# A change to a kernel

A Trainium2 kernel in raw Bass. Each change is traced through the code before it is run; then its result is given, and at the end why.

## The inputs

The reference program's inputs, by name, type and shape:

~~~text
x: float32 [3125, 128]
src: int32 [50000]
dst: int32 [50000]
edge_type_64: int32 [50000]
edge_weight1: float32 [50000, 1]
L0_gnn_W_in: float32 [128, 64]
L0_gnn_b_in: float32 [64]
L0_gnn_W_out: float32 [64, 128]
L0_gnn_b_out: float32 [128]
L1_gnn_weight: float32 [16, 128, 128]
L1_gnn_w_comp: float32 [64, 16]
L1_gnn_h_bias: float32 [128]
L1_gnn_loop_weight: float32 [128, 128]
~~~

## The kernel

This version passes the check below. Parts that the changes do not touch are left out, as marked.

~~~python
from contextlib import ExitStack
import numpy as np
import concourse.bass as bass
from concourse import mybir
F32 = mybir.dt.float32
BF16 = mybir.dt.bfloat16
I32 = mybir.dt.int32
I16 = mybir.dt.int16
U16 = mybir.dt.uint16
ALU = mybir.AluOpType
ACT = mybir.ActivationFunctionType
AX = mybir.AxisListType
ds = bass.ds
P = 128
N = 3125
E = 50000
FEAT = 128
HID = 64
BASES = 16
TYPES = 64
LAYERS = 3
EPS = 1e-5
NG = -(-N // P)
NPAD = NG * P
NT = -(-E // P)
TAIL = E - (NT - 1) * P
TC = -(-NT // P)
WIN = 16
WPG = P // WIN
NW = NG * WPG
HI = P // WIN
LO = NPAD // HI
S = NT + NW - 1
U = 10
TURNS = S // U
HALF = S // 2
RING = 4
FAR = 60000
CCH = 8
CHALF = CCH * P // 2
CBUF = 4
GCH = 16
GRING = 2 * GCH
BATCH = 5
NB = NG // BATCH
PC0 = 11
CT_TURNS = -(-NT // CCH)
H_TURNS = -(-NG // 4)
PART = 3 * HID
AT = 320
SLOT = 256
def tiles_view(flat, c0, c1):
    return flat[c0 * P * P:c1 * P * P].rearrange("(c t e) -> t c e", t=P, e=P)
def build(nc, x, src, dst, etype, norm, W_in, b_in, W_out, b_out, weight, w_comp, h_bias, loop_w, out):
    assert TURNS * U == S
    ctx = ExitStack()
    with ctx:
        def sb(name, shape, dt):
            return ctx.enter_context(nc.sbuf_tensor(name, shape, dt))
        def sem(name):
            return ctx.enter_context(nc.semaphore(name))
        coef_dram = nc.dram_tensor("coef_dram", (P, CT_TURNS * CCH * BASES), F32, kind="Internal").ap()
        h2_dram = nc.dram_tensor("h2_dram", (NPAD, FEAT), F32, kind="Internal").ap()
        CT = sb("CT", [P, NG, NPAD], BF16)
        u0 = sb("u0", [P, NG, PART], BF16)
        ohbuf = sb("ohbuf", [P, U * (P + LO)], BF16)
        acc = sb("acc", [P, NG, HID], F32)
        stage = sb("stage", [P, RING, LO], BF16)
        keyP = sb("keyP", [P, S], F32)
        loP = sb("loP", [P, S], F32)
        dlP = sb("dlP", [P, S], F32)
        src_col = sb("src_col", [P, NT], I32)
        iota16 = sb("iota16", [P, LO], I16)
        ident = sb("ident", [P, P], F32)
# ... lines 75 to 77 left out
        small = sb("small", [P, 8, NG], F32)
# ... lines 79 to 92 left out
        cbuf = cbuf.rearrange("p (b e) -> p b e", b=CBUF)
        ps = ctx.enter_context(nc.psum_tensor("ps", [P, 8, 512], F32))
        psf = ps[:, :, :].rearrange("p b n -> p (b n)")
        late = CT[:, :, :].rearrange("p g n -> p (g n)").bitcast(F32)
        at = [0]
        def carve(n):
            at[0] += n
            assert at[0] <= late.shape[1]
            return late[:, at[0] - n:at[0]]
# ... lines 102 to 127 left out
        x_sb = carve(NG * FEAT).rearrange("p (g f) -> p g f", g=NG)
        hT = carve(2 * 4 * P).rearrange("p (b n) -> p b n", b=2)
        stats = carve(NG * 6).rearrange("p (g k) -> p g k", g=NG)
        mv = carve(NG * 2).rearrange("p (g k) -> p g k", g=NG)
# ... lines 132 to 134 left out
        after = CT[:, :, :].rearrange("p g n -> p (g n)").bitcast(F32)
        at2 = [0]
        def carve2(n):
            at2[0] += n
            assert at2[0] <= after.shape[1]
            return after[:, at2[0] - n:at2[0]]
        coef = carve2(NT * BASES).rearrange("p (t b) -> p t b", b=BASES)
        wrel = carve2(BASES * FEAT).rearrange("p (b o) -> p b o", b=BASES)
        loopw = carve2(FEAT)
        hb = carve2(1)
        wout = carve2(FEAT)[0:HID]
        bout = carve2(FEAT)
        x2 = carve2(NG * FEAT).rearrange("p (g f) -> p g f", g=NG)
        xb = carve2(NG * FEAT).rearrange("p (g f) -> p g f", g=NG)
        h2 = carve2(NG * FEAT).rearrange("p (g f) -> p g f", g=NG)
        relu_out = carve2(NPAD)
        fT = carve2(BATCH * P)[0:HID]
        h2T = carve2(NPAD)
        stats2 = carve2(NG * 6).rearrange("p (g k) -> p g k", g=NG)
        mv2 = carve2(NG * 2).rearrange("p (g k) -> p g k", g=NG)
        gring = carve2(GRING * FEAT).rearrange("p (r f) -> p r f", r=GRING)
        gpair = carve2(U * FEAT).rearrange("p (u f) -> p u f", u=U)
        kpair = carve2(U * WIN * BASES).rearrange("p (u d b) -> p u d b", u=U, b=BASES)
# ... lines 158 to 164 left out
        dve_c = sem("dve_c")
# ... lines 166 to 176 left out
        coef_st = sem("coef_st")
# ... lines 178 to 182 left out
        u_ready = sem("u_ready")
        prop_done = sem("prop_done")
        prop_read = sem("prop_read")
        fin_pe = sem("fin_pe")
        fin_dve = sem("fin_dve")
        fin_act = sem("fin_act")
        fin_pool = sem("fin_pool")
        h2_st = sem("h2_st")
        ld_two = sem("ld_two")
        ld_coef = sem("ld_coef")
        g_in = [sem(f"g_in{i}") for i in range(GRING)]
        gathered = sem("gathered")
        slots2 = sem("slots2")
        pair_in = sem("pair_in")
# ... lines 197 to 204 left out
        def _(sp):
            sp.wait_ge(pool_c, 5)
            full = TC - 1
            rest = NT - 1 - full * P
            for row, flat in ((dst_i, dst), (src_i, src), (norm_f, norm)):
                sp.dma_start(row[:, 0:full, :], tiles_view(flat, 0, full)).then_inc(ld_edge, 16)
                sp.dma_start(row[0:rest, full, :],
                             flat[full * P * P:(NT - 1) * P].rearrange("(t e) -> t e", e=P)).then_inc(ld_edge, 16)
                sp.dma_start(row[rest:rest + 1, full, 0:TAIL],
                             flat[(NT - 1) * P:E].rearrange("(t e) -> t e", t=1)).then_inc(ld_edge, 16)
            sp.dma_start(x_sb[:, 0:NG - 1, :], x[0:(NG - 1) * P].rearrange("(g p) f -> p g f", p=P)).then_inc(ld_x, 16)
            sp.dma_start(x_sb[0:N - (NG - 1) * P, NG - 1, :], x[(NG - 1) * P:N]).then_inc(ld_x, 16)
            sp.dma_start(win_sb[:], W_in).then_inc(ld_par, 16)
            sp.dma_start(bin_sb[:], b_in.unsqueeze(0).broadcast_to([P, HID])).then_inc(ld_par, 16)
            for h in range(2):
                sp.dma_start(wc_sb[h * TYPES:(h + 1) * TYPES, h, :], w_comp).then_inc(ld_par, 16)
            with sp.Fori(0, NG) as g:
                for j in range(WPG):
                    sp.wait_ge(staged, g * WPG + (j + 1))
                    sp.dma_start(CT[WIN * j:WIN * (j + 1), ds(g, 1), :].rearrange("d a (h l) -> d (a h) l", h=HI),
                                 stage[:, j % RING, :]).then_inc(ct_in[j % RING], 16)
            sp.wait_ge(prop_done, LAYERS * NG)
            sp.dma_start(xb[:, 0:NG - 1, :], x[0:(NG - 1) * P].rearrange("(g p) f -> p g f", p=P)).then_inc(ld_two, 16)
            sp.wait_ge(fin_pool, 1)
            sp.dma_start(xb[0:N - (NG - 1) * P, NG - 1, :], x[(NG - 1) * P:N]).then_inc(ld_two, 16)
            sp.dma_start(wout[:], W_out).then_inc(ld_two, 16)
            sp.dma_start(bout[:], b_out.unsqueeze(0).broadcast_to([P, FEAT])).then_inc(ld_two, 16)
            sp.dma_start(loopw[:], loop_w).then_inc(ld_two, 16)
            sp.dma_start(hb[:], h_bias.unsqueeze(1)).then_inc(ld_two, 16)
            sp.dma_start(wrel[:], weight.rearrange("b i o -> i b o")).then_inc(ld_two, 16)
            sp.wait_ge(coef_st, 16 * CT_TURNS)
            sp.dma_start(coef[:], coef_dram[:, 0:NT * BASES]).then_inc(ld_coef, 16)
            for b in range(NB):
                sp.wait_ge(fin_act, 4 * b + 3)
                sp.dma_start(h2_dram[b * BATCH * P:(b + 1) * BATCH * P].rearrange("(g p) f -> p g f", p=P),
                             h2[:, b * BATCH:(b + 1) * BATCH, :]).then_inc(h2_st, 16)
            with sp.Fori(0, NT // GRING) as k:
                for i in range(GRING):
                    sp.wait_ge(g_in[i], (k + 1) * 16)
                    sp.sem_inc(gathered, 1)
            for i in range(NT % GRING):
                sp.wait_ge(g_in[i], 16 * (NT // GRING + 1))
                sp.sem_inc(gathered, 1)
            for b in range(NB):
                sp.wait_ge(ogrp, b + 1)
                lo, hi = b * BATCH, (b + 1) * BATCH
                if b < NB - 1:
                    sp.dma_start(out[lo * P:hi * P].rearrange("(g p) f -> p g f", p=P), h2[:, lo:hi, :]).then_inc(ost, 16)
                else:
                    sp.dma_start(out[lo * P:(hi - 1) * P].rearrange("(g p) f -> p g f", p=P),
                                 h2[:, lo:hi - 1, :]).then_inc(ost, 16)
                    sp.dma_start(out[(hi - 1) * P:N], h2[0:N - (hi - 1) * P, hi - 1, :]).then_inc(ost, 16)
            sp.wait_ge(ost, 16 * (NB + 1))
        @block.gpsimd
        def _(pool):
            pool.memset(dst_i[:, TC - 1, :], FAR).then_inc(pool_c, 1)
            pool.memset(src_i[:, TC - 1, :], 0).then_inc(pool_c, 1)
            pool.memset(norm_f[:, TC - 1, :], 0.0).then_inc(pool_c, 1)
            pool.memset(x_sb[:, NG - 1, :], 0.0).then_inc(pool_c, 1)
            pool.memset(wc_sb[:], 0.0).then_inc(pool_c, 1)
            pool.iota(iota_i[:], pattern=[[1, S]], base=0, channel_multiplier=0).then_inc(pool_c, 1)
# ... lines 266 to 273 left out
            def load_types(turn, b):
                lo = turn * (CCH * P)
                span = slice(lo, lo + CCH * P) if isinstance(turn, int) else ds(lo, CCH * P)
                pool.dma_start(cbuf[:, b, :].bitcast(I32),
                               etype[span].rearrange("(h e) -> h e", h=2).unsqueeze(1)
                               .broadcast_to([2, TYPES, CHALF])).then_inc(et_in[b], 16)
            def type_rows(b, loaded):
                pool.wait_ge(et_in[b], loaded)
                pool.sem_inc(passed, 1)
                pool.tensor_scalar(cbuf[:, b, :], cbuf[:, b, :].bitcast(I32), typ[:, 0:1], None,
                                   ALU.is_equal).then_inc(typed, 1)
            def store_coefs(turn):
                pool.wait_ge(coef_cp, turn + 1)
                at = turn * (CCH * BASES)
                span = slice(at, at + CCH * BASES) if isinstance(turn, int) else ds(at, CCH * BASES)
                pool.dma_start(coef_dram[:, span], coef_out[:]).then_inc(coef_st, 16)
# ... lines 290 to 304 left out
            pool.dma_start(cbuf[0:TYPES, 0, :].bitcast(I32), etype[first_edge:first_edge + CHALF].unsqueeze(0)
                           .broadcast_to([TYPES, CHALF])).then_inc(et_in[0], 16)
            rest = E - first_edge - CHALF
            pool.dma_start(cbuf[TYPES:P, 0, 0:rest].bitcast(I32), etype[first_edge + CHALF:E].unsqueeze(0)
                           .broadcast_to([TYPES, rest])).then_inc(et_in[0], 16)
            type_rows(3, loads)
            store_coefs(last - 3)
            type_rows(0, loads + 32)
            for turn in range(last - 2, last + 1):
                store_coefs(turn)
            pool.wait_ge(prop_done, LAYERS * NG)
            pool.memset(xb[:, NG - 1, :], 0.0).then_inc(fin_pool, 1)
            pool.wait_ge(ld_two, 16 * 7)
            pool.tensor_tensor(xb[:, :, :], xb[:, :, :], bout.unsqueeze(1).broadcast_to([P, NG, FEAT]),
                               ALU.add).then_inc(fin_pool, 1)
            pool.wait_ge(h2_st, 16 * NB)
            def gather(k, half, n, wait):
                if wait:
                    pool.load(reg_t, tab_tile[0:1, ds(k * GCH - GCH, 1)])
                    pool.wait_ge(pair_in, pool.snap(reg_t))
                    pool.sem_inc(passed, 1)
                src_at = ds(k * GCH, n) if not isinstance(k, int) else slice(k * GCH, k * GCH + n)
                pool.tensor_copy(idx_st[:, half, 0:n], src_col[:, src_at]).then_inc(idx_ok, 1)
                pool.wait_ge(idx_ok, k + 1)
                pool.sem_inc(passed, 1)
                for i in range(n):
                    pool.indirect_dma_start(out=gring[:, half * GCH + i, :], out_offset=None, in_=h2_dram,
                                            in_offset=bass.IndirectOffsetOnAxis(ap=idx_st[:, half, i:i + 1], axis=0)
                                            ).then_inc(g_in[half * GCH + i], 16)
            reg_t = pool.alloc_register("tile_pos")
            gather(0, 0, GCH, False)
# ... lines 336 to 341 left out
        def _(dve):
            count = [0]
            def step(ins, wait=True):
                count[0] += 1
                ins.then_inc(dve_c, 1)
                if wait:
                    dve.wait_ge(dve_c, count[0])
# ... lines 349 to 408 left out
                                   None, ALU.mult))
            dve.sem_inc(tables_in, 1)
            dve.wait_ge(ld_x, 32)
            norm_stats(dve, step, x_sb, stats, mv, 0, NG)
            dve.sem_inc(fin_dve, 1)
            dve.wait_ge(act_c, 1)
            norm_scales(dve, step, mv, small, 0, NG)
            dve.sem_inc(fin_dve, 1)
            dve.wait_ge(ld_par, 64)
            for q in range(-(-NG // 4)):
                n = min(4, NG - 4 * q)
                dve.wait_ge(hmul, q + 1)
                dve.tensor_tensor(acc[:, 4 * q:4 * q + n, :],
                                       ps[:, 2 + q % 2, 0:n * HID].rearrange("p (g h) -> p g h", h=HID),
                                       bin_sb[:, :].unsqueeze(1).broadcast_to([P, n, HID]), ALU.add).then_inc(hread, 1)
            dve.wait_ge(hread, H_TURNS)
            dve.sem_inc(setup_over, 1)
            def finish_coefs(c, first=False):
                dve.wait_ge(coef_mm, 1 if first else c + 1)
                if not first:
                    dve.wait_ge(coef_st, c * 16)
                tiles = slice(0, CCH) if first else ds(c * CCH, CCH)
                dve.tensor_tensor(coef_out[:].rearrange("p (t b) -> p t b", b=BASES),
                                  ps[:, 4, 0:CCH * BASES].rearrange("p (t b) -> p t b", b=BASES),
                                  norm_col[:, tiles].unsqueeze(2).broadcast_to([P, CCH, BASES]),
                                  ALU.mult).then_inc(coef_cp, 1)
            def onehots(c, coefs=True):
                first = isinstance(c, int) and c == 0
                for u in range(U):
                    if not first and u % 5 == 0:
                        dve.wait_ge(pairs_done, c * U + (u + 5 - U))
                    s = c * U + u
                    col = slice(s, s + 1) if isinstance(s, int) else ds(s, 1)
                    dve.tensor_scalar(ohA[:, u, :], iota16[:, 0:P], keyP[:, col], None, ALU.is_equal).then_inc(oh_ready, 1)
                    dve.tensor_scalar(ohB[:, u, :], iota16[:], loP[:, col], None, ALU.is_equal).then_inc(oh_ready, 1)
                    if coefs and u == U // 2:
                        finish_coefs(c - 1, isinstance(c, int))
# ... lines 446 to 451 left out
            dve.wait_ge(deg_done, 1)
            deg = ps[:, 7, 0:NG]
            step(dve.tensor_scalar(small[:, 2, :], deg, 1.0, None, ALU.max))
            dve.sem_inc(fin_dve, 1)
            step(dve.tensor_scalar(small[:, 3, :], deg, 0.0, None, ALU.is_gt), False)
            dve.wait_ge(act_c, 2 + NG)
            step(dve.reciprocal(small[:, 4, :], small[:, 4, :]))
            step(dve.tensor_tensor(dis[:], small[:, 4, :], small[:, 3, :], ALU.mult))
            def scaled(k, b):
                return v_tmp[:, k], dis[:, b * BATCH:(b + 1) * BATCH].unsqueeze(2).broadcast_to([P, BATCH, HID])
            def thirds(u, b):
                rows = u[:, b * BATCH:(b + 1) * BATCH, :].rearrange("p g (k h) -> p g k h", k=3)
                v, r = v_tmp[:, 0], v_tmp[:, 1]
                step(dve.tensor_copy(rows[:, :, 0, :], v))
                step(dve.tensor_tensor(r, v, rows[:, :, 0, :], ALU.subtract))
                step(dve.tensor_copy(rows[:, :, 1, :], r))
                step(dve.tensor_tensor(rows[:, :, 2, :], r, rows[:, :, 1, :], ALU.subtract))
                dve.sem_inc(u_ready, 1)
            for b in range(NB):
                v, dis_b = scaled(0, b)
                step(dve.tensor_tensor(v, acc[:, b * BATCH:(b + 1) * BATCH, :], dis_b, ALU.mult))
                thirds(u0, b)
            for layer in range(LAYERS):
                for b in range(NB):
                    got = layer * NB + b
                    dve.wait_ge(prop_done, (got + 1) * BATCH)
                    sums = psf[:, (got % 2) * 1536:(got % 2) * 1536 + BATCH * SLOT].rearrange(
                        "p (g k) -> p g k", k=SLOT)
# ... lines 480 to 488 left out
                    if layer < LAYERS - 1:
                        step(dve.tensor_tensor(v, v, dis_b, ALU.mult))
                        thirds(u1 if layer % 2 == 0 else u0, b)
            dve.wait_ge(dve_c, count[0])
            dve.sem_inc(fin_dve, 1)
            dve.wait_ge(fin_pool, 2)
            for b in range(NB):
                gs = slice(b * BATCH, (b + 1) * BATCH)
                dve.wait_ge(fin_pe, 3 * b + 2)
                step(dve.tensor_tensor(x2[:, gs, :], psf[:, 1024:1024 + BATCH * P].rearrange("p (g f) -> p g f", f=P),
                                       xb[:, gs, :], ALU.add))
                norm_stats(dve, step, x2, stats2, mv2, b * BATCH, (b + 1) * BATCH)
                dve.sem_inc(fin_dve, 1)
                dve.wait_ge(fin_act, 4 * b + 2)
                norm_scales(dve, step, mv2, small, b * BATCH, (b + 1) * BATCH)
                dve.sem_inc(fin_dve, 1)
            dve.wait_ge(ld_coef, 16)
            regs = [dve.alloc_register(f"pair{i}") for i in range(3 * U)]
            iota_w = iota16[:, 0:WIN].unsqueeze(2).broadcast_to([P, WIN, BASES])
            def operands(c, first=False):
                dve.load(regs, tab_dve[0:1, slice(c, c + 1) if isinstance(c, int) else ds(c, 1), :, :]
                         .rearrange("p c k u -> p (c k u)"))
                for u in range(U):
                    if not first and u % 5 == 0:
                        dve.wait_ge(pairs2, c * U + (u + 5 - U))
                    s = c * U + u
                    tile1 = dve.snap(regs[u], min_val=1, max_val=NT)
                    tile = dve.snap(regs[U + u], min_val=0, max_val=NT - 1)
                    slot = dve.snap(regs[2 * U + u], min_val=0, max_val=GRING - 1)
                    dve.wait_ge(gathered, tile1)
                    dve.tensor_copy(gpair[:, u:u + 1, :], gring[:, ds(slot, 1), :]).then_inc(pair_in, 1)
                    col = slice(s, s + 1) if isinstance(s, int) else ds(s, 1)
                    dve.scalar_tensor_tensor(kpair[:, u, :, :], iota_w, dlP[:, col],
                                             coef[:, ds(tile, 1), :].broadcast_to([P, WIN, BASES]),
                                             ALU.is_equal, ALU.mult).then_inc(pair_in, 1)
            operands(0, first=True)
            with dve.Fori(1, TURNS) as c:
                operands(c)
            for b in range(NB):
                gs = slice(b * BATCH, (b + 1) * BATCH)
                dve.wait_ge(tail, b + 1)
                at = (b % 2) * 1024
                dve.tensor_tensor(h2[:, gs, :], x2[:, gs, :],
                                  psf[:, at:at + BATCH * P].rearrange("p (g f) -> p g f", f=P), ALU.add).then_inc(ogrp, 1)
        @block.tensor
        def _(pe):
# ... lines 535 to 580 left out
            def slots(c):
                pe.load(regs, tab_pe[0:1, slice(c, c + 1) if isinstance(c, int) else ds(c, 1), :, :]
                        .rearrange("p c k u -> p (c k u)"))
            def count_pairs(c, b=None, first=False):
                slots(c)
                for u in range(U):
# ... lines 587 to 591 left out
                    pe.matmul(ps[:, ds(slot, 1), 0:LO], ohA[:, u, :], ohB[:, u, :], start=False, stop=True,
                              skip_group_check=True).then_inc(pairs_done, 1)
                    if b is not None and u == U // 2:
                        if not first:
# ... lines 596 to 612 left out
                    last = pe.matmul(ps[:, 7, m:m + 1], CT[:, k, m * P:(m + 1) * P], ones_bf[:, 0:1],
                                     start=(k == 0), stop=(k == NG - 1))
            last.then_inc(deg_done, 1)
            for layer in range(LAYERS):
                u = u0 if layer % 2 == 0 else u1
                pe.wait_ge(u_ready, (layer + 1) * NB)
                for b in range(NB):
                    got = layer * NB + b
                    if got >= 2:
                        pe.wait_ge(prop_read, got - 1)
                    for i in range(BATCH):
                        m = b * BATCH + i
                        at = (got % 2) * 1536 + i * SLOT
                        for k in range(NG):
                            last = pe.matmul(psf[:, at:at + PART], CT[:, k, m * P:(m + 1) * P], u[:, k, :],
                                             start=(k == 0), stop=(k == NG - 1))
                        last.then_inc(prop_done, 1)
            pe.wait_ge(fin_dve, 4)
            pe.wait_ge(ld_two, 16 * 7)
            for b in range(NB):
                for i in range(BATCH):
                    last = pe.transpose(psf[0:HID, i * P:(i + 1) * P], acc[:, b * BATCH + i, :], ident[:])
                last.then_inc(fin_pe, 1)
                pe.wait_ge(fin_act, 4 * b + 1)
                if b:
                    pe.wait_ge(fin_dve, 3 + 2 * b)
                for i in range(BATCH):
                    last = pe.matmul(psf[:, 1024 + i * P:1024 + (i + 1) * P], fT[:, i * P:(i + 1) * P], wout[:],
                                     start=True, stop=True)
                last.then_inc(fin_pe, 1)
                pe.wait_ge(fin_act, 4 * b + 3)
                for i in range(BATCH):
                    last = pe.transpose(psf[:, 2048 + i * P:2048 + (i + 1) * P], h2[:, b * BATCH + i, :], ident[:])
                last.then_inc(fin_pe, 1)
            pe.wait_ge(fin_dve, 4 + 2 * NB)
            pe.wait_ge(fin_act, 4 * NB)
            for r in range(RING):
                pe.matmul(ps[:, r, :], zb, zw, start=True, stop=True).then_inc(slots2, 1)
            greg = [pe.alloc_register(f"grp{i}") for i in range(2)]
            def group_output(g):
                half = g % 2
                pe.wait_ge(zcopied, g * WPG + WPG)
                pe.wait_ge(routed, g + 1)
                bank = ps[:, ds(half + RING, 1), 0:P].rearrange("p a n -> p (a n)")
                for b in range(BASES):
                    rows = zsb[:, ds(half, 1), :, b].rearrange("p a d -> p (a d)")
                    pe.matmul(bank, wrel[:, b, :], rows, start=(b == 0), stop=False)
                pe.matmul(bank, loopw[:], h2T[:, ds(g * P, P)], start=False, stop=True).then_inc(zgrp, 1)
            def sum_pairs(c):
                slots(c)
                for u in range(U):
                    s = c * U + u
                    window1 = pe.snap(regs[u], min_val=1, max_val=NW + 1)
                    slot = pe.snap(regs[U + u], min_val=0, max_val=RING - 1)
                    pe.wait_ge(pair_in, s * 2 + 2)
                    pe.wait_ge(slots2, window1)
                    pe.matmul(ps[:, ds(slot, 1), 0:WIN * BASES], gpair[:, u, :],
                              kpair[:, u, :, :].rearrange("p d b -> p (d b)"), start=False, stop=True,
                              skip_group_check=True).then_inc(pairs2, 1)
            with pe.Fori(0, TURNS) as c:
                sum_pairs(c)
# ... lines 674 to 688 left out
                last.then_inc(tail, 1)
        @block.scalar
        def _(act):
            act.wait_ge(fin_dve, 1)
            act.activation(small[:, 0, :], mv[:, :, 1], ACT.Sqrt).then_inc(act_c, 1)
            act.wait_ge(fin_dve, 2)
            for g in range(NG):
                act.activation(x_sb[:, g, :], x_sb[:, g, :], ACT.Relu, bias=small[:, 1, g:g + 1],
                               scale=small[:, 0, g:g + 1]).then_inc(act_c, 1)
            for q in range(H_TURNS):
                n = min(4, NG - 4 * q)
                act.wait_ge(htrans, q + 1)
                if q >= 2:
                    act.wait_ge(hmul, q - 1)
                act.copy(hT[:, q % 2, 0:n * P], ps[:, q % 2, 0:n * P]).then_inc(hcopied, 1)
            act.wait_ge(tables_in, 3)
            wreg = [act.alloc_register(f"end{i}") for i in range(WPG)]
            def copy_windows(g, first=False):
                act.load(wreg, tab_end[0:1, slice(0, WPG) if first else ds(g * WPG, WPG)])
                for j in range(WPG):
                    act.wait_ge(pairs_done, act.snap(wreg[j], min_val=1, max_val=S))
                    if not (first and j < RING):
                        act.wait_ge(ct_in[j % RING], g * 32 + (16 if j >= RING else 0))
                    act.copy(stage[:, j % RING, :], ps[:, j % RING, 0:LO]).then_inc(staged, 1)
                    act.wait_ge(staged, g * WPG + (j + 1))
                    act.copy(ps[:, j % RING, 0:LO], zeros[:]).then_inc(slots_free, 1)
            copy_windows(0, first=True)
            with act.Fori(1, NG) as g:
                copy_windows(g)
            act.wait_ge(fin_dve, 3)
            act.activation(small[:, 4, :], small[:, 2, :], ACT.Sqrt).then_inc(act_c, 1)
            for b in range(NB):
                act.wait_ge(fin_pe, 3 * b + 1)
                act.mul(fT[:], psf[0:HID, 0:BATCH * P], 1.0 / (LAYERS + 1)).then_inc(fin_act, 1)
                act.wait_ge(fin_dve, 5 + 2 * b)
                gs = slice(b * BATCH, (b + 1) * BATCH)
                act.activation(small[:, 0, gs], mv2[:, gs, 1], ACT.Sqrt).then_inc(fin_act, 1)
                act.wait_ge(fin_dve, 6 + 2 * b)
                for i in range(BATCH):
                    g = b * BATCH + i
                    last = act.activation(h2[:, g, :], x2[:, g, :], ACT.Relu, bias=small[:, 1, g:g + 1],
                                          scale=small[:, 0, g:g + 1])
                    last.then_inc(act_n, 1)
                act.wait_ge(act_n, (b + 1) * BATCH)
                act.sem_inc(fin_act, 1)
                act.wait_ge(fin_pe, 3 * b + 3)
                act.copy(h2T[:, b * BATCH * P:(b + 1) * BATCH * P], psf[:, 2048:2048 + BATCH * P]).then_inc(fin_act, 1)
            act.sem_inc(routed, 2)
            def copy_sums(g, half, wait=True):
                act.load(wreg, tab_end[0:1, ds(g * WPG, WPG) if wait else slice(g * WPG, (g + 1) * WPG)])
                for j in range(WPG):
                    act.wait_ge(pairs2, act.snap(wreg[j], min_val=1, max_val=S))
                    act.copy(zsb[:, half, j * WIN:(j + 1) * WIN, :].rearrange("p d b -> p (d b)"),
                             ps[:, j % RING, 0:WIN * BASES]).then_inc(zcopied, 1)
                    act.wait_ge(zcopied, g * WPG + (j + 1))
                    act.copy(ps[:, j % RING, 0:WIN * BASES], zeros[:, 0:WIN * BASES]).then_inc(slots2, 1)
            def route(g, half):
                act.wait_ge(zgrp, g + 1)
                at = slice(g * P, (g + 1) * P) if isinstance(g, int) else ds(g * P, P)
                act.activation(relu_out[:, at], ps[:, RING + half, 0:P], ACT.Relu, bias=hb[:, 0:1]).then_inc(routed, 1)
            copy_sums(0, 0, False)
            copy_sums(1, 1, False)
# ... lines 751 to 755 left out
            copy_sums(NG - 1, 0, False)
            route(NG - 2, 1)
            route(NG - 1, 0)
def norm_stats(dve, step, rows, stats, mv, lo, hi):
    for g in range(lo, hi):
        step(dve.bn_stats(stats[:, g, :], rows[:, g, :]), g == hi - 1)
    for g in range(lo, hi):
        step(dve.bn_aggr(mv[:, g, :], stats[:, g, :]), g == hi - 1)
    step(dve.tensor_scalar(mv[:, lo:hi, 1], mv[:, lo:hi, 1], EPS, None, ALU.add))
def norm_scales(dve, step, mv, small, lo, hi):
    step(dve.reciprocal(small[:, 0, lo:hi], small[:, 0, lo:hi]))
    step(dve.scalar_tensor_tensor(small[:, 1, lo:hi], mv[:, lo:hi, 0], -1.0, small[:, 0, lo:hi], ALU.mult, ALU.mult))
_ORDER = ("x", "src", "dst", "edge_type_64", "edge_weight1", "L0_gnn_W_in", "L0_gnn_b_in", "L0_gnn_W_out",
          "L0_gnn_b_out", "L1_gnn_weight", "L1_gnn_w_comp", "L1_gnn_h_bias", "L1_gnn_loop_weight")
def kernel(**inputs):
# ... lines 771 to 774 left out
    for name in _ORDER:
# ... lines 776 to 779 left out
        args.append(nc.dram_tensor(name, a.shape, mybir.dt.from_np(a.dtype), kind="ExternalInput").ap())
    out = nc.dram_tensor("out", (N, FEAT), F32, kind="ExternalOutput").ap()
# ... lines 782 to 784 left out
~~~

## The check

Each version is built for the chip and then run in the instruction-level simulator with its race detector on. The run must end, and the outputs must be finite and agree with the reference within bounds. A version can fail by a data race, a semaphore race, a deadlock, NaN or inf, wrong values, a read of memory that it has not written, or a refusal by the build. The simulator fills memory that was never written with NaN and refuses most reads of bytes that still belong to an earlier tile. The race detector takes semaphore waits and drains, with what follows from them, as order. Queue order serves between TensorE's matmuls and transposes, except in the row-tile case below; on another engine it does not order a compute instruction's write after an earlier compute instruction's read, whatever the distance. It also counts as data races, when nothing orders them, two engines on one PSUM bank and 32-partition quadrant, reads included; two matmuls from different row tiles of one tiling mode into one bank and quadrant; and two Pool instructions in which different Q7 cores both read or both write the same 16 partitions, the cores being counted from each operand's start partition. A wait on an engine's compute instruction covers its earlier compute instructions. Most reads of SBUF or PSUM bytes last written under another tensor's name are refused, padding included.

## Change 1, to the kernel above

~~~diff
--- before.py
+++ after.py
@@ -60,14 +60,15 @@
         def sem(name):
             return ctx.enter_context(nc.semaphore(name))
         coef_dram = nc.dram_tensor("coef_dram", (P, CT_TURNS * CCH * BASES), F32, kind="Internal").ap()
+        x2_dram = nc.dram_tensor("x2_dram", (NPAD, FEAT), F32, kind="Internal").ap()
         h2_dram = nc.dram_tensor("h2_dram", (NPAD, FEAT), F32, kind="Internal").ap()
         CT = sb("CT", [P, NG, NPAD], BF16)
         u0 = sb("u0", [P, NG, PART], BF16)
         ohbuf = sb("ohbuf", [P, U * (P + LO)], BF16)
         acc = sb("acc", [P, NG, HID], F32)
         stage = sb("stage", [P, RING, LO], BF16)
-        keyP = sb("keyP", [P, S], F32)
-        loP = sb("loP", [P, S], F32)
+        keys = sb("keys", [P, 2 * S], F32)
+        keyP, loP = keys[:, 0:S], keys[:, S:2 * S]
         dlP = sb("dlP", [P, S], F32)
         src_col = sb("src_col", [P, NT], I32)
         iota16 = sb("iota16", [P, LO], I16)
@@ -93,6 +94,18 @@
         cbuf = cbuf.rearrange("p (b e) -> p b e", b=CBUF)
         ps = ctx.enter_context(nc.psum_tensor("ps", [P, 8, 512], F32))
         psf = ps[:, :, :].rearrange("p b n -> p (b n)")
+        between = ohbuf[:, 0:4 * 2 * BATCH * P].bitcast(F32).rearrange("p (k g f) -> p k g f", k=4, g=BATCH)
+        x2b, h2b = between[:, 0:2], between[:, 2:4]
+        at = [0]
+        def carve_keys(n):
+            at[0] += n
+            assert at[0] <= 2 * S
+            return keys[:, at[0] - n:at[0]]
+        fT = carve_keys((BATCH + 1) // 2 * P)
+        wout2 = carve_keys(2 * FEAT).rearrange("p (h f) -> p h f", h=2)
+        bout = carve_keys(FEAT)
+        stats2 = carve_keys(NG * 6).rearrange("p (g k) -> p g k", g=NG)
+        mv2 = carve_keys(NG * 2).rearrange("p (g k) -> p g k", g=NG)
         late = CT[:, :, :].rearrange("p g n -> p (g n)").bitcast(F32)
         at = [0]
         def carve(n):
@@ -142,16 +155,10 @@
         wrel = carve2(BASES * FEAT).rearrange("p (b o) -> p b o", b=BASES)
         loopw = carve2(FEAT)
         hb = carve2(1)
-        wout = carve2(FEAT)[0:HID]
-        bout = carve2(FEAT)
         x2 = carve2(NG * FEAT).rearrange("p (g f) -> p g f", g=NG)
-        xb = carve2(NG * FEAT).rearrange("p (g f) -> p g f", g=NG)
         h2 = carve2(NG * FEAT).rearrange("p (g f) -> p g f", g=NG)
         relu_out = carve2(NPAD)
-        fT = carve2(BATCH * P)[0:HID]
         h2T = carve2(NPAD)
-        stats2 = carve2(NG * 6).rearrange("p (g k) -> p g k", g=NG)
-        mv2 = carve2(NG * 2).rearrange("p (g k) -> p g k", g=NG)
         gring = carve2(GRING * FEAT).rearrange("p (r f) -> p r f", r=GRING)
         gpair = carve2(U * FEAT).rearrange("p (u f) -> p u f", u=U)
         kpair = carve2(U * WIN * BASES).rearrange("p (u d b) -> p u d b", u=U, b=BASES)
@@ -183,13 +190,31 @@
         u_ready = sem("u_ready")
         prop_done = sem("prop_done")
         prop_read = sem("prop_read")
-        fin_pe = sem("fin_pe")
-        fin_dve = sem("fin_dve")
-        fin_act = sem("fin_act")
-        fin_pool = sem("fin_pool")
-        h2_st = sem("h2_st")
+        norm_made = sem("norm_made")
+        deg_cut = sem("deg_cut")
+        out_zero = sem("out_zero")
+        ld_out = sem("ld_out")
+        x_in = [sem(f"x_in{b}") for b in range(2)]
+        biased = sem("biased")
+        acc_done = sem("acc_done")
+        acc_turned = sem("acc_turned")
+        acc_c = sem("acc_c")
+        acc_copied = sem("acc_copied")
+        out_mm = sem("out_mm")
+        x2_added = sem("x2_added")
+        x2_made = sem("x2_made")
+        std_made = sem("std_made")
+        scales_made = sem("scales_made")
+        h2_made = sem("h2_made")
+        x2_st = [sem(f"x2_st{b}") for b in range(2)]
+        h2_st = [sem(f"h2_st{b}") for b in range(2)]
         ld_two = sem("ld_two")
         ld_coef = sem("ld_coef")
+        ld_coefs = sem("ld_coefs")
+        h2_in = sem("h2_in")
+        x2_in = sem("x2_in")
+        h2_turned = sem("h2_turned")
+        h2_copied = sem("h2_copied")
         g_in = [sem(f"g_in{i}") for i in range(GRING)]
         gathered = sem("gathered")
         slots2 = sem("slots2")
@@ -223,21 +248,46 @@
                     sp.wait_ge(staged, g * WPG + (j + 1))
                     sp.dma_start(CT[WIN * j:WIN * (j + 1), ds(g, 1), :].rearrange("d a (h l) -> d (a h) l", h=HI),
                                  stage[:, j % RING, :]).then_inc(ct_in[j % RING], 16)
-            sp.wait_ge(prop_done, LAYERS * NG)
-            sp.dma_start(xb[:, 0:NG - 1, :], x[0:(NG - 1) * P].rearrange("(g p) f -> p g f", p=P)).then_inc(ld_two, 16)
-            sp.wait_ge(fin_pool, 1)
-            sp.dma_start(xb[0:N - (NG - 1) * P, NG - 1, :], x[(NG - 1) * P:N]).then_inc(ld_two, 16)
-            sp.dma_start(wout[:], W_out).then_inc(ld_two, 16)
-            sp.dma_start(bout[:], b_out.unsqueeze(0).broadcast_to([P, FEAT])).then_inc(ld_two, 16)
-            sp.dma_start(loopw[:], loop_w).then_inc(ld_two, 16)
-            sp.dma_start(hb[:], h_bias.unsqueeze(1)).then_inc(ld_two, 16)
-            sp.dma_start(wrel[:], weight.rearrange("b i o -> i b o")).then_inc(ld_two, 16)
-            sp.wait_ge(coef_st, 16 * CT_TURNS)
-            sp.dma_start(coef[:], coef_dram[:, 0:NT * BASES]).then_inc(ld_coef, 16)
+            sp.wait_ge(prop_done, (LAYERS - 1) * NG)
+            sp.wait_ge(out_zero, 1)
+            for h in range(2):
+                sp.dma_start(wout2[h * HID:(h + 1) * HID, h, :], W_out).then_inc(ld_out, 16)
+            sp.dma_start(bout, b_out.unsqueeze(0).broadcast_to([P, FEAT])).then_inc(ld_out, 16)
+            def batch_rows(t, b):
+                return t[b * BATCH * P:(b + 1) * BATCH * P].rearrange("(g p) f -> p g f", p=P)
+            def load_x(b):
+                if b < NB - 1:
+                    sp.dma_start(x2b[:, b % 2], batch_rows(x, b)).then_inc(x_in[b % 2], 16)
+                else:
+                    sp.dma_start(x2b[:, b % 2, 0:BATCH - 1, :],
+                                 x[b * BATCH * P:(NG - 1) * P].rearrange("(g p) f -> p g f", p=P)).then_inc(x_in[b % 2], 16)
+                    sp.dma_start(x2b[0:N - (NG - 1) * P, b % 2, BATCH - 1, :], x[(NG - 1) * P:N]).then_inc(x_in[b % 2], 16)
+            load_x(0)
+            load_x(1)
             for b in range(NB):
-                sp.wait_ge(fin_act, 4 * b + 3)
-                sp.dma_start(h2_dram[b * BATCH * P:(b + 1) * BATCH * P].rearrange("(g p) f -> p g f", p=P),
-                             h2[:, b * BATCH:(b + 1) * BATCH, :]).then_inc(h2_st, 16)
+                if b == NB - 2:
+                    sp.wait_ge(prop_done, LAYERS * NG)
+                    sp.dma_start(wrel[:], weight.rearrange("b i o -> i b o")).then_inc(ld_two, 16)
+                    sp.dma_start(loopw[:], loop_w).then_inc(ld_two, 16)
+                    sp.dma_start(hb[:], h_bias.unsqueeze(1)).then_inc(ld_two, 16)
+                    sp.wait_ge(coef_st, 16 * CT_TURNS)
+                    sp.dma_start(coef[:, 0:U, :].rearrange("p t b -> p (t b)"),
+                                 coef_dram[:, 0:U * BASES]).then_inc(ld_coef, 16)
+                sp.wait_ge(x2_made, b + 1)
+                sp.dma_start(batch_rows(x2_dram, b), x2b[:, b % 2]).then_inc(x2_st[b % 2], 16)
+                sp.wait_ge(h2_made, (b + 1) * BATCH)
+                sp.dma_start(batch_rows(h2_dram, b), h2b[:, b % 2]).then_inc(h2_st[b % 2], 16)
+                if b + 2 < NB:
+                    sp.wait_ge(x2_st[b % 2], 16 * (b // 2 + 1))
+                    load_x(b + 2)
+            sp.dma_start(coef[:, U:NT, :].rearrange("p t b -> p (t b)"),
+                         coef_dram[:, U * BASES:NT * BASES]).then_inc(ld_coefs, 16)
+            for b in range(2):
+                sp.wait_ge(h2_st[b], 16 * ((NB + 1 - b) // 2))
+            sp.dma_start(h2[:], h2_dram.rearrange("(g p) f -> p g f", p=P)).then_inc(h2_in, 16)
+            for b in range(2):
+                sp.wait_ge(x2_st[b], 16 * ((NB + 1 - b) // 2))
+            sp.dma_start(x2[:], x2_dram.rearrange("(g p) f -> p g f", p=P)).then_inc(x2_in, 16)
             with sp.Fori(0, NT // GRING) as k:
                 for i in range(GRING):
                     sp.wait_ge(g_in[i], (k + 1) * 16)
@@ -312,12 +362,15 @@
             type_rows(0, loads + 32)
             for turn in range(last - 2, last + 1):
                 store_coefs(turn)
-            pool.wait_ge(prop_done, LAYERS * NG)
-            pool.memset(xb[:, NG - 1, :], 0.0).then_inc(fin_pool, 1)
-            pool.wait_ge(ld_two, 16 * 7)
-            pool.tensor_tensor(xb[:, :, :], xb[:, :, :], bout.unsqueeze(1).broadcast_to([P, NG, FEAT]),
-                               ALU.add).then_inc(fin_pool, 1)
-            pool.wait_ge(h2_st, 16 * NB)
+            pool.wait_ge(prop_done, 1)
+            pool.memset(wout2[:], 0.0).then_inc(out_zero, 1)
+            pool.wait_ge(ld_out, 48)
+            for b in range(NB):
+                pool.wait_ge(x_in[b % 2], 16 * (b // 2 + 1) + (16 if b == NB - 1 else 0))
+                pool.tensor_tensor(x2b[:, b % 2], x2b[:, b % 2], bout.unsqueeze(1).broadcast_to([P, BATCH, FEAT]),
+                                   ALU.add).then_inc(biased, 1)
+            for b in range(2):
+                pool.wait_ge(h2_st[b], 16 * ((NB + 1 - b) // 2))
             def gather(k, half, n, wait):
                 if wait:
                     pool.load(reg_t, tab_tile[0:1, ds(k * GCH - GCH, 1)])
@@ -409,11 +462,11 @@
                                    None, ALU.mult))
             dve.sem_inc(tables_in, 1)
             dve.wait_ge(ld_x, 32)
-            norm_stats(dve, step, x_sb, stats, mv, 0, NG)
-            dve.sem_inc(fin_dve, 1)
+            norm_stats(dve, step, x_sb, stats, mv, NG)
+            dve.sem_inc(norm_made, 1)
             dve.wait_ge(act_c, 1)
             norm_scales(dve, step, mv, small, 0, NG)
-            dve.sem_inc(fin_dve, 1)
+            dve.sem_inc(norm_made, 1)
             dve.wait_ge(ld_par, 64)
             for q in range(-(-NG // 4)):
                 n = min(4, NG - 4 * q)
@@ -452,7 +505,7 @@
             dve.wait_ge(deg_done, 1)
             deg = ps[:, 7, 0:NG]
             step(dve.tensor_scalar(small[:, 2, :], deg, 1.0, None, ALU.max))
-            dve.sem_inc(fin_dve, 1)
+            dve.sem_inc(deg_cut, 1)
             step(dve.tensor_scalar(small[:, 3, :], deg, 0.0, None, ALU.is_gt), False)
             dve.wait_ge(act_c, 2 + NG)
             step(dve.reciprocal(small[:, 4, :], small[:, 4, :]))
@@ -471,6 +524,20 @@
                 v, dis_b = scaled(0, b)
                 step(dve.tensor_tensor(v, acc[:, b * BATCH:(b + 1) * BATCH, :], dis_b, ALU.mult))
                 thirds(u0, b)
+            def between_blocks(b):
+                dve.wait_ge(out_mm, b + 1)
+                dve.wait_ge(biased, b + 1)
+                rows = x2b[:, b % 2]
+                step(dve.tensor_tensor(rows[:, 0:4, :], ps[:, 7, :].rearrange("p (g f) -> p g f", f=FEAT),
+                                       rows[:, 0:4, :], ALU.add), False)
+                step(dve.tensor_tensor(rows[:, 4, :], ps[:, 6, 384:512], rows[:, 4, :], ALU.add))
+                dve.sem_inc(x2_added, 1)
+                gs = slice(b * BATCH, (b + 1) * BATCH)
+                norm_stats(dve, step, rows, stats2[:, gs, :], mv2[:, gs, :], BATCH)
+                dve.sem_inc(x2_made, 1)
+                dve.wait_ge(std_made, b + 1)
+                norm_scales(dve, step, mv2, small, b * BATCH, (b + 1) * BATCH)
+                dve.sem_inc(scales_made, 1)
             for layer in range(LAYERS):
                 for b in range(NB):
                     got = layer * NB + b
@@ -489,19 +556,12 @@
                     if layer < LAYERS - 1:
                         step(dve.tensor_tensor(v, v, dis_b, ALU.mult))
                         thirds(u1 if layer % 2 == 0 else u0, b)
-            dve.wait_ge(dve_c, count[0])
-            dve.sem_inc(fin_dve, 1)
-            dve.wait_ge(fin_pool, 2)
-            for b in range(NB):
-                gs = slice(b * BATCH, (b + 1) * BATCH)
-                dve.wait_ge(fin_pe, 3 * b + 2)
-                step(dve.tensor_tensor(x2[:, gs, :], psf[:, 1024:1024 + BATCH * P].rearrange("p (g f) -> p g f", f=P),
-                                       xb[:, gs, :], ALU.add))
-                norm_stats(dve, step, x2, stats2, mv2, b * BATCH, (b + 1) * BATCH)
-                dve.sem_inc(fin_dve, 1)
-                dve.wait_ge(fin_act, 4 * b + 2)
-                norm_scales(dve, step, mv2, small, b * BATCH, (b + 1) * BATCH)
-                dve.sem_inc(fin_dve, 1)
+                    else:
+                        dve.wait_ge(dve_c, count[0])
+                        dve.sem_inc(acc_done, 1)
+                        if b:
+                            between_blocks(b - 1)
+            between_blocks(NB - 1)
             dve.wait_ge(ld_coef, 16)
             regs = [dve.alloc_register(f"pair{i}") for i in range(3 * U)]
             iota_w = iota16[:, 0:WIN].unsqueeze(2).broadcast_to([P, WIN, BASES])
@@ -522,8 +582,10 @@
                                              coef[:, ds(tile, 1), :].broadcast_to([P, WIN, BASES]),
                                              ALU.is_equal, ALU.mult).then_inc(pair_in, 1)
             operands(0, first=True)
+            dve.wait_ge(ld_coefs, 16)
             with dve.Fori(1, TURNS) as c:
                 operands(c)
+            dve.wait_ge(x2_in, 16)
             for b in range(NB):
                 gs = slice(b * BATCH, (b + 1) * BATCH)
                 dve.wait_ge(tail, b + 1)
@@ -613,41 +675,67 @@
                     last = pe.matmul(ps[:, 7, m:m + 1], CT[:, k, m * P:(m + 1) * P], ones_bf[:, 0:1],
                                      start=(k == 0), stop=(k == NG - 1))
             last.then_inc(deg_done, 1)
+            def turn_acc(b):
+                pe.wait_ge(acc_done, b + 1)
+                if b:
+                    pe.wait_ge(x2_added, b)
+                for i in range(0, BATCH, 2):
+                    n = min(2, BATCH - i)
+                    rows = acc[:, b * BATCH + i:b * BATCH + i + n, :].rearrange("p g h -> p (g h)")
+                    last = pe.transpose(ps[0:n * HID, 6, i // 2 * P:(i // 2 + 1) * P], rows, ident[:])
+                last.then_inc(acc_turned, 1)
+            def times_w_out(b):
+                pe.wait_ge(acc_copied, b + 1)
+                for k in range(2):
+                    pe.matmul(ps[:, 7, k * 2 * P:(k + 1) * 2 * P], fT[:, k * P:(k + 1) * P],
+                              wout2[:].rearrange("p h f -> p (h f)"), start=True, stop=True)
+                pe.matmul(ps[:, 6, 3 * P:4 * P], fT[0:HID, 2 * P:3 * P], wout2[0:HID, 0, :],
+                          start=True, stop=True).then_inc(out_mm, 1)
             for layer in range(LAYERS):
                 u = u0 if layer % 2 == 0 else u1
-                pe.wait_ge(u_ready, (layer + 1) * NB)
                 for b in range(NB):
                     got = layer * NB + b
                     if got >= 2:
                         pe.wait_ge(prop_read, got - 1)
-                    for i in range(BATCH):
+                    def sums(i, lo, hi):
                         m = b * BATCH + i
                         at = (got % 2) * 1536 + i * SLOT
-                        for k in range(NG):
-                            last = pe.matmul(psf[:, at:at + PART], CT[:, k, m * P:(m + 1) * P], u[:, k, :],
-                                             start=(k == 0), stop=(k == NG - 1))
-                        last.then_inc(prop_done, 1)
-            pe.wait_ge(fin_dve, 4)
-            pe.wait_ge(ld_two, 16 * 7)
-            for b in range(NB):
-                for i in range(BATCH):
-                    last = pe.transpose(psf[0:HID, i * P:(i + 1) * P], acc[:, b * BATCH + i, :], ident[:])
-                last.then_inc(fin_pe, 1)
-                pe.wait_ge(fin_act, 4 * b + 1)
-                if b:
-                    pe.wait_ge(fin_dve, 3 + 2 * b)
-                for i in range(BATCH):
-                    last = pe.matmul(psf[:, 1024 + i * P:1024 + (i + 1) * P], fT[:, i * P:(i + 1) * P], wout[:],
-                                     start=True, stop=True)
-                last.then_inc(fin_pe, 1)
-                pe.wait_ge(fin_act, 4 * b + 3)
-                for i in range(BATCH):
-                    last = pe.transpose(psf[:, 2048 + i * P:2048 + (i + 1) * P], h2[:, b * BATCH + i, :], ident[:])
-                last.then_inc(fin_pe, 1)
-            pe.wait_ge(fin_dve, 4 + 2 * NB)
-            pe.wait_ge(fin_act, 4 * NB)
+                        for k in range(lo, hi):
+                            ins = pe.matmul(psf[:, at:at + PART], CT[:, k, m * P:(m + 1) * P], u[:, k, :],
+                                            start=(k == 0), stop=(k == NG - 1))
+                        if hi == NG:
+                            ins.then_inc(prop_done, 1)
+                    if b == 0:
+                        for part in range(NB):
+                            pe.wait_ge(u_ready, layer * NB + part + 1)
+                            for i in range(0, BATCH, 2):
+                                sums(i, part * BATCH, (part + 1) * BATCH)
+                        for i in range(1, BATCH, 2):
+                            sums(i, 0, NG)
+                    else:
+                        for i in range(BATCH):
+                            sums(i, 0, NG)
+                            if layer == LAYERS - 1 and i == 2:
+                                if b == 1:
+                                    pe.wait_ge(ld_out, 48)
+                                turn_acc(b - 1)
+                            if layer == LAYERS - 1 and i == 4:
+                                times_w_out(b - 1)
+            turn_acc(NB - 1)
+            times_w_out(NB - 1)
+            pe.wait_ge(x2_made, NB)
             for r in range(RING):
                 pe.matmul(ps[:, r, :], zb, zw, start=True, stop=True).then_inc(slots2, 1)
+            pe.wait_ge(h2_in, 16)
+            for b in range(NB):
+                if b >= 2:
+                    pe.wait_ge(h2_copied, b - 1)
+                for i in range(BATCH):
+                    at = 2048 + (b % 2) * 1024 + i * P
+                    last = pe.transpose(psf[:, at:at + P], h2[:, b * BATCH + i, :], ident[:])
+                last.then_inc(h2_turned, 1)
+            pe.wait_ge(h2_copied, NB)
+            pe.wait_ge(ld_two, 48)
             greg = [pe.alloc_register(f"grp{i}") for i in range(2)]
             def group_output(g):
                 half = g % 2
@@ -689,9 +777,9 @@
                 last.then_inc(tail, 1)
         @block.scalar
         def _(act):
-            act.wait_ge(fin_dve, 1)
+            act.wait_ge(norm_made, 1)
             act.activation(small[:, 0, :], mv[:, :, 1], ACT.Sqrt).then_inc(act_c, 1)
-            act.wait_ge(fin_dve, 2)
+            act.wait_ge(norm_made, 2)
             for g in range(NG):
                 act.activation(x_sb[:, g, :], x_sb[:, g, :], ACT.Relu, bias=small[:, 1, g:g + 1],
                                scale=small[:, 0, g:g + 1]).then_inc(act_c, 1)
@@ -715,24 +803,36 @@
             copy_windows(0, first=True)
             with act.Fori(1, NG) as g:
                 copy_windows(g)
-            act.wait_ge(fin_dve, 3)
+            act.wait_ge(deg_cut, 1)
             act.activation(small[:, 4, :], small[:, 2, :], ACT.Sqrt).then_inc(act_c, 1)
-            for b in range(NB):
-                act.wait_ge(fin_pe, 3 * b + 1)
-                act.mul(fT[:], psf[0:HID, 0:BATCH * P], 1.0 / (LAYERS + 1)).then_inc(fin_act, 1)
-                act.wait_ge(fin_dve, 5 + 2 * b)
+            def copy_acc(b):
+                act.wait_ge(acc_turned, b + 1)
+                if b:
+                    act.wait_ge(out_mm, b)
+                act.mul(fT[:, 0:2 * P], ps[:, 6, 0:2 * P], 1.0 / (LAYERS + 1)).then_inc(acc_c, 1)
+                act.mul(fT[0:HID, 2 * P:], ps[0:HID, 6, 2 * P:3 * P], 1.0 / (LAYERS + 1)).then_inc(acc_c, 1)
+                act.wait_ge(acc_c, 2 * b + 2)
+                act.sem_inc(acc_copied, 1)
+            def make_h2(b):
+                act.wait_ge(x2_made, b + 1)
                 gs = slice(b * BATCH, (b + 1) * BATCH)
-                act.activation(small[:, 0, gs], mv2[:, gs, 1], ACT.Sqrt).then_inc(fin_act, 1)
-                act.wait_ge(fin_dve, 6 + 2 * b)
+                act.activation(small[:, 0, gs], mv2[:, gs, 1], ACT.Sqrt).then_inc(std_made, 1)
+                act.wait_ge(scales_made, b + 1)
+                if b >= 2:
+                    act.wait_ge(h2_st[b % 2], 16 * (b // 2))
                 for i in range(BATCH):
                     g = b * BATCH + i
-                    last = act.activation(h2[:, g, :], x2[:, g, :], ACT.Relu, bias=small[:, 1, g:g + 1],
-                                          scale=small[:, 0, g:g + 1])
-                    last.then_inc(act_n, 1)
-                act.wait_ge(act_n, (b + 1) * BATCH)
-                act.sem_inc(fin_act, 1)
-                act.wait_ge(fin_pe, 3 * b + 3)
-                act.copy(h2T[:, b * BATCH * P:(b + 1) * BATCH * P], psf[:, 2048:2048 + BATCH * P]).then_inc(fin_act, 1)
+                    act.activation(h2b[:, b % 2, i, :], x2b[:, b % 2, i, :], ACT.Relu, bias=small[:, 1, g:g + 1],
+                                   scale=small[:, 0, g:g + 1]).then_inc(h2_made, 1)
+            for b in range(NB):
+                copy_acc(b)
+                if b:
+                    make_h2(b - 1)
+            make_h2(NB - 1)
+            for b in range(NB):
+                act.wait_ge(h2_turned, b + 1)
+                at = 2048 + (b % 2) * 1024
+                act.copy(h2T[:, b * BATCH * P:(b + 1) * BATCH * P], psf[:, at:at + BATCH * P]).then_inc(h2_copied, 1)
             act.sem_inc(routed, 2)
             def copy_sums(g, half, wait=True):
                 act.load(wreg, tab_end[0:1, ds(g * WPG, WPG) if wait else slice(g * WPG, (g + 1) * WPG)])
@@ -756,12 +856,12 @@
             copy_sums(NG - 1, 0, False)
             route(NG - 2, 1)
             route(NG - 1, 0)
-def norm_stats(dve, step, rows, stats, mv, lo, hi):
-    for g in range(lo, hi):
-        step(dve.bn_stats(stats[:, g, :], rows[:, g, :]), g == hi - 1)
-    for g in range(lo, hi):
-        step(dve.bn_aggr(mv[:, g, :], stats[:, g, :]), g == hi - 1)
-    step(dve.tensor_scalar(mv[:, lo:hi, 1], mv[:, lo:hi, 1], EPS, None, ALU.add))
+def norm_stats(dve, step, rows, stats, mv, n):
+    for g in range(n):
+        step(dve.bn_stats(stats[:, g, :], rows[:, g, :]), g == n - 1)
+    for g in range(n):
+        step(dve.bn_aggr(mv[:, g, :], stats[:, g, :]), g == n - 1)
+    step(dve.tensor_scalar(mv[:, 0:n, 1], mv[:, 0:n, 1], EPS, None, ALU.add))
 def norm_scales(dve, step, mv, small, lo, hi):
     step(dve.reciprocal(small[:, 0, lo:hi], small[:, 0, lo:hi]))
     step(dve.scalar_tensor_tensor(small[:, 1, lo:hi], mv[:, lo:hi, 0], -1.0, small[:, 0, lo:hi], ALU.mult, ALU.mult))
~~~

### Trace

1. The diff, hunk by hunk.
- `x2_dram` is new; `keyP` and `loP` become halves of `keys`.
- `x2b`, `h2b` are carved from `ohbuf`; `fT`, `wout2`, `bout`, `stats2`, `mv2` from `keys`.
- The `carve2` list loses six entries.
- The `fin_*` semaphores give way to about twenty named ones; `x_in`, `x2_st`, `h2_st` are per parity.
- SP loads x per batch, stores x2 and h2, loads `coef` in two parts, and reloads h2 and x2.
- Pool clears `wout2` and adds the bias per batch.
- DVE gains `between_blocks`, inside layer 2.
- PE interleaves sums for b=0, and adds `turn_acc`, `times_w_out` (banks 6, 7) and later h2 transposes (banks 4-7).
- ACT gains `copy_acc` and `make_h2`, and the h2T copies move to a later loop. `norm_stats` takes n.

2. Sizes. LO = 400, so `ohbuf` holds 10*528 = 5280 bf16; `between` takes 4*2*5*128 = 5120, or 2560 F32 = 4*5*128. S = 391+200-1 = 590, so `keys` holds 1180; the carve takes 384+256+128+150+50 = 968. `keys` equals the two old tensors in size, and the CT carve shrinks.

3. Do old users of these bytes still run? `keyP` and `loP` feed the DVE one-hots. Pool clears `wout2` after `pool.wait_ge(prop_done, 1)`; that increment follows `u_ready` 5, which DVE posts after all one-hots. ACT writes `fT` after `acc_turned`, later still. The homes of `u1` and `v_tmp` are in lines left out. SP loads `x2b` only after `prop_done` 50, when layers 0 and 1 are complete, so a `u1` in `ohbuf` would be dead. No printed line places `v_tmp` there.

4. Interleaved accumulation at b=0. For even `got`, i = 0, 2, 4 start at 0, 512, 1024: banks 0, 1, 2. For odd `got` they use banks 3, 4, 5. The Trainium skill says a start clears bits over the bank it writes, so two open groups in one bank would lose sums. The open groups are in three banks, and i = 1, 3 start once 0 and 2 are finished. Cleared bits leave the data alone.

5. `u_ready`. Layer 1 waits on 6..10, and `thirds(u1, b)` posts 6..10 in layer 0. Got 5 uses banks 3-5 after `prop_read` 4, which covers got 3. `u0` is rewritten from got 5, after `prop_done` 30, so layer 0 has no reader left.

6. Progress in layer 2. PE b=1: `turn_acc(0)` wants `acc_done` 1, which needs `prop_done` 55, met. `times_w_out(0)` follows i=4 and wants `acc_copied` 1, from ACT's `copy_acc(0)`. DVE finishes b=1, posts `acc_done` 2, then enters `between_blocks(0)` with `out_mm` 1. It posts `x2_added` 1 and `x2_made` 1, then wants `std_made` 1. ACT is at `copy_acc(1)`, needing `acc_turned` 2: PE's `turn_acc(1)` wants `acc_done` 2 and `x2_added` 1, both posted. PE b=3 needs `prop_read` 12, from got 11, before that block. The last trip: `copy_acc(4)` precedes `make_h2(3)`; `turn_acc(4)` wants `acc_done` 5 and `x2_added` 4, both posted before DVE waits for `std_made` 4. The chain advances.

7. Can SP starve it? SP at b=3 waits `prop_done` 75. PE finishing needs `turn_acc(3)` with `x2_added` 3, hence `biased` 3 and `load_x(2)`, issued in SP's b=0 turn. `x2_added` 4 needs `load_x(3)`, issued at b=1. SP's b=2 turn wants `h2_made` 15, from `make_h2(2)` after `copy_acc(3)`, which PE enables at b=4, i=2. No cycle.

8. Counts. `x_in[0]` gets 16, 16, then 32 for batch 4: waits are 16, 32, 64. `x_in[1]` waits are 16, 32. `h2_st` ends at 48 and 32, matching `(NB + 1 - b) // 2`. `x2_st` is the same. `load_x(b+2)` is issued after `x2_made`, `h2_made` and the full `x2_st`, so no increment from a later batch can fill an earlier wait.

9. Reuse of `x2b`. `load_x(2)` overwrites what DVE, ACT and the store read; `x2_made` 1, `h2_made` 5 and `x2_st[0]` 16 close it. `h2b` is rewritten at b=2 after `h2_st[0]` 16, at b=4 after 32. The last load fills 53 rows of the fifth group. The other rows hold batch 2's x2 values, finite and written, and affect only nodes above N; outputs stop at N.

10. Banks 6 and 7. Transposes write bank 6, 0:384; ACT reads them; PE writes 384:512 after `acc_copied`. DVE reads bank 7 and bank 6 after `out_mm`; `turn_acc(b+1)` waits `x2_added` b+1. Bank 7 is rewritten only after that. ACT overwrites `fT` after `out_mm` b. No two engines meet in these banks.

11. Algebra and shapes. A pair of 64-wide groups transposed gives g0 in rows 0-63 and g1 in 64-127. `wout2` is block diagonal, cleared then loaded (`out_zero`, then `ld_out` 48), so its 256 columns are the two products. The fifth group uses K=64. Moving width 256 in F32 fits one bank. DVE adds take one PSUM input each.

12. Statistics. `small[:, 0, gs]` was last read by ACT's x activations, and DVE waited `act_c` 27. The `stats2` slices are written before reading, with waits in `step`. The unwaited first add touches groups 0-3, the next group 4; the second's wait covers both.

13. After layer 2. wrel, loopw, hb and coef enter CT after `prop_done` 75; PE waits `ld_two` 48. Turn 0 covers pairs 0..9, whose tiles are at most 9, inside `coef[:, 0:U]`; `ld_coefs` guards later turns. h2 and x2 reloads follow both stores' full counts. `gring` writes follow `h2_st`, hence 75. `zb` matmuls into banks 0-3 follow `x2_made` 5, after DVE's last sums read.

14. h2 transposes use banks 4-5 and 6-7 alternately: b=2 waits `h2_copied` 1, b=3 waits 2. Bank 6-7's prior DVE reads precede `x2_made` 5. `h2_copied` 5 precedes `group_output` in banks 4, 5. DVE's final adds wait `x2_in` and `tail`.

15. Weighing. No fault emerged. The riskiest access is the x load into `ohbuf` during propagation, closed by `sp.wait_ge(prop_done, (LAYERS - 1) * NG)` so far as the printed lines show; the unseen placement of `v_tmp` is the residual doubt. The forecast is a pass.

Verdict before the run: it passes the check (chance of passing: 82 in 100).

### Result

The version passed the check.

## Why change 1 passed

A near version failed with a data race:

~~~text
PsumBankConflict: PSUM bank conflict (core 0): PE WRITE(ps) and the earlier PE WRITE(ps) both use PSUM bank 7, partitions 0-31, and nothing orders them: the earlier instruction is PE instruction #3017 and engine PE is only synchronized with PE instructions through #2966. PSUM collision: two Tensor Engine matmuls from different row tiles (stationary operands at SBUF partitions 0 and 64, tiling mode 64x128) write the same PSUM bank quadrant (partitions 0-127 and 0-127) without ordering. The PE array runs different row tiles of one tiling mode concurrently; on trn2 this is NRT error 1004 (PSUM_COLLISION) at 4 or more fp32 columns per matmul and silently wrong sums at 1-2 columns.
[cut]
~~~

From that version to this one:

~~~diff
--- before.py
+++ after.py
@@ -97,9 +97,14 @@
         between = ohbuf[:, 0:4 * 2 * BATCH * P].bitcast(F32).rearrange("p (k g f) -> p k g f", k=4, g=BATCH)
         x2b, h2b = between[:, 0:2], between[:, 2:4]
-        fT = keys[:, 0:(BATCH + 1) // 2 * P]
-        wout = keys[:, BATCH * P:BATCH * P + FEAT]
-        bout = keys[:, BATCH * P + FEAT:BATCH * P + 2 * FEAT]
-        stats2 = keys[:, BATCH * P + 2 * FEAT:BATCH * P + 2 * FEAT + NG * 6].rearrange("p (g k) -> p g k", g=NG)
-        mv2 = keys[:, BATCH * P + 2 * FEAT + NG * 6:BATCH * P + 2 * FEAT + NG * 8].rearrange("p (g k) -> p g k", g=NG)
+        at = [0]
+        def carve_keys(n):
+            at[0] += n
+            assert at[0] <= 2 * S
+            return keys[:, at[0] - n:at[0]]
+        fT = carve_keys((BATCH + 1) // 2 * P)
+        wout2 = carve_keys(2 * FEAT).rearrange("p (h f) -> p h f", h=2)
+        bout = carve_keys(FEAT)
+        stats2 = carve_keys(NG * 6).rearrange("p (g k) -> p g k", g=NG)
+        mv2 = carve_keys(NG * 2).rearrange("p (g k) -> p g k", g=NG)
         late = CT[:, :, :].rearrange("p g n -> p (g n)").bitcast(F32)
         at = [0]
@@ -188,4 +193,5 @@
         norm_made = sem("norm_made")
         deg_cut = sem("deg_cut")
+        out_zero = sem("out_zero")
         ld_out = sem("ld_out")
         x_in = [sem(f"x_in{b}") for b in range(2)]
@@ -244,6 +250,7 @@
                                  stage[:, j % RING, :]).then_inc(ct_in[j % RING], 16)
             sp.wait_ge(prop_done, (LAYERS - 1) * NG)
+            sp.wait_ge(out_zero, 1)
             for h in range(2):
-                sp.dma_start(wout[h * HID:(h + 1) * HID], W_out).then_inc(ld_out, 16)
+                sp.dma_start(wout2[h * HID:(h + 1) * HID, h, :], W_out).then_inc(ld_out, 16)
             sp.dma_start(bout, b_out.unsqueeze(0).broadcast_to([P, FEAT])).then_inc(ld_out, 16)
             def batch_rows(t, b):
@@ -356,4 +363,6 @@
             for turn in range(last - 2, last + 1):
                 store_coefs(turn)
+            pool.wait_ge(prop_done, 1)
+            pool.memset(wout2[:], 0.0).then_inc(out_zero, 1)
             pool.wait_ge(ld_out, 48)
             for b in range(NB):
@@ -678,10 +687,9 @@
             def times_w_out(b):
                 pe.wait_ge(acc_copied, b + 1)
-                for i in range(BATCH):
-                    at = 7 * 512 + i * P if i < 4 else 7 * 512 - P
-                    half = slice(i % 2 * HID, (i % 2 + 1) * HID)
-                    last = pe.matmul(psf[:, at:at + P], fT[half, i // 2 * P:(i // 2 + 1) * P], wout[half],
-                                     start=True, stop=True)
-                last.then_inc(out_mm, 1)
+                for k in range(2):
+                    pe.matmul(ps[:, 7, k * 2 * P:(k + 1) * 2 * P], fT[:, k * P:(k + 1) * P],
+                              wout2[:].rearrange("p h f -> p (h f)"), start=True, stop=True)
+                pe.matmul(ps[:, 6, 3 * P:4 * P], fT[0:HID, 2 * P:3 * P], wout2[0:HID, 0, :],
+                          start=True, stop=True).then_inc(out_mm, 1)
             for layer in range(LAYERS):
                 u = u0 if layer % 2 == 0 else u1
~~~

The easiest place to break is `times_w_out`. A paired transpose leaves one group's features on `fT` rows 0-63 and the next group's on rows 64-127. Multiplying each half by its own 64-row copy of `W_out` puts stationary operands at partitions 0 and 64. With outputs side by side in bank 7, those are two row tiles of one tiling mode on one bank and quadrant.

The near version did that: `half = slice(i % 2 * HID, (i % 2 + 1) * HID)`, with `i < 4` all in bank 7. Its message names partitions 0 and 64, mode 64x128, bank 7. The pair is likely i=0 and i=1. Queue order does not serve there. The message, the check and the Trainium skill's page on PSUM agree, and that page reports error 1004, or silently wrong sums at 1-2 columns.

This version passes `fT[:, k * P:(k + 1) * P]`, all 128 rows, against a block-diagonal `wout2`, so both bank 7 matmuls use the full array height. The zero blocks keep the groups apart: `pool.memset(wout2[:], 0.0).then_inc(out_zero, 1)`, `sp.wait_ge(out_zero, 1)`, then `W_out` into block h of rows h*64. The one 64-row matmul, for the fifth group, writes bank 6 from partition 0. The next transposes there wait for `x2_added`.

On a chip. No chip run of this version is shown, and a pass in the simulator leaves that open.

The trace in hindsight. The forecast was right. Step 11 came nearest to the deciding point: it established the block-diagonal `wout2`, the clear before the load and K=64 for the fifth group. It took them as algebra and shapes and never asked about row tiles. Step 10 showed that no two engines meet in banks 6 and 7, but did not test matmul against matmul, the pair on which the near version failed. Step 15 therefore named another access, the x load into `ohbuf`, as the riskiest. The simulator pass settles for this run the doubt about where `v_tmp` lies, which steps 3 and 15 rested on left-out lines.

To carry over. When a change packs two 64-row operands into one 128-partition tile and multiplies them separately, check the start partition and height of each stationary operand against its output bank: row tiles 0 and 64 of one tiling mode may not write one bank and quadrant unordered. A full-height product with a zero-padded block-diagonal operand avoids this, if the clear is ordered before the block loads.
